# A change to a kernel

A Trainium2 kernel in Tile for eight cores. Each change is traced through the code before it is run; then its result is given, and at the end why.

## The inputs

From the reference program:

~~~python
kernel_name = 'mk_conv_preact_d2_conv_nchw256_r2_78ec61'
_drawn_inputs = setup_float32
def setup_float32(seed: int=0):
    np.random.seed(seed)
    _w = jnp.asarray
    def _rec_inputs():
        import jax
        import jax.numpy as jnp
        _gk = jax.random.key(0)
        x = -0.0003929 + 0.9999 * jax.random.normal(jax.random.fold_in(_gk, 1), (16, 128, 32, 32), jnp.float32)
        return x
    x = _rec_inputs()
    def _L0_conv_setup():
        import math
        import jax, jax.numpy as jnp
        from jax import lax
        import numpy as np
        DN = ('NCHW', 'OIHW', 'NCHW')
        key = jax.random.key(0)
        k0, k1, k2, k3, k4, k5 = jax.random.split(key, 6)
        n, c, h, w = (16, 128, 32, 32)
        x = jax.random.normal(k0, (n, c, h, w), jnp.float32)
        b1 = math.sqrt(3.0 / h)
        p1 = jax.random.uniform(k1, (h, c // 8), jnp.float32, -b1, b1)
        p3 = jax.random.normal(k2, (c, 1, 9, 9), jnp.float32) * 0.05
        p4 = jax.random.normal(k3, (c, 4, 5, 1), jnp.float32) * 0.05
        b5 = math.sqrt(3.0 / (c * w // 8))
        p5 = jax.random.uniform(k4, (c // 8, w, 1, 3 * c), jnp.float32, -b5, b5)
        p6 = jax.random.normal(k5, (c, 1, 1, 3), jnp.float32) * 0.3
        return {'x': x, 'p1': p1, 'p3': p3, 'p4': p4, 'p5': p5, 'p6': p6}
    _L0_conv_all = _L0_conv_setup()
    _L0_conv_in = {k: v for k, v in _L0_conv_all.items() if k in ('p1', 'p3', 'p4', 'p5', 'p6')}
    del _L0_conv_all
    def _L1_conv_setup():
        import jax, jax.numpy as jnp
        import numpy as np
        BN_EPS = 1e-05
        def _haar_details(x):
            B, C, H, W = x.shape
            xb = x.reshape(B, C, H // 2, 2, W // 2, 2)
            p = xb[:, :, :, 0, :, 0]
            q = xb[:, :, :, 0, :, 1]
            r = xb[:, :, :, 1, :, 0]
            s = xb[:, :, :, 1, :, 1]
            cH = (p + q - r - s) * 0.5
            cV = (p - q + r - s) * 0.5
            cD = (p - q - r + s) * 0.5
            return (cH, cV, cD)
        key = jax.random.key(0)
        k1, k2 = jax.random.split(key)
        B, C, H, W = (8, 128, 64, 64)
        x = jax.random.normal(k1, (B, C, H, W), dtype=jnp.float32)
        conv_w = jax.random.normal(k2, (C, 4 * C), dtype=jnp.float32) * (1.0 / np.sqrt(4 * C))
        gamma = jnp.ones((C,), dtype=jnp.float32)
        beta = jnp.zeros((C,), dtype=jnp.float32)
        return {'x': x, 'conv_w': conv_w, 'gamma': gamma, 'beta': beta}
    _L1_conv_all = _L1_conv_setup()
    _L1_conv_in = {k: v for k, v in _L1_conv_all.items() if k in ('conv_w', 'gamma', 'beta')}
    del _L1_conv_all
    return {'x': x, 'L0_conv_p1': _L0_conv_in['p1'], 'L0_conv_p3': _L0_conv_in['p3'], 'L0_conv_p4': _L0_conv_in['p4'], 'L0_conv_p5': _L0_conv_in['p5'], 'L0_conv_p6': _L0_conv_in['p6'], 'L1_conv_conv_w': _L1_conv_in['conv_w'], 'L1_conv_gamma': _L1_conv_in['gamma'], 'L1_conv_beta': _L1_conv_in['beta']}
def setup_float32(seed=0):
    import zlib
    import numpy as np
    out = dict(_drawn_inputs(seed))
    spreads = {'L1_conv_gamma': (1.0, 0.2), 'L1_conv_beta': (0.0, 0.1)}
    factors = {}
    for name, (base, spread) in spreads.items():
        noise = np.random.default_rng([zlib.crc32(name.encode()), seed]).standard_normal(out[name].shape)
        drawn = base * np.exp(spread * noise) if base else spread * noise
        out[name] = jnp.asarray(drawn.astype(out[name].dtype))
    for name, factor in factors.items():
        out[name] = (out[name] * factor).astype(out[name].dtype)
    return out
def setup_inputs():
    return {k: jnp.asarray(v).astype(jnp.bfloat16) for k, v in setup_float32(0).items()}
~~~

## The kernel

This version passes the check below.

~~~python
import numpy as np
import ml_dtypes
from concourse import mybir
import concourse.bass as bass
from concourse.libnrt import PhysicalAddress, get_dma_mask_from_physical, logical_to_physical_core_id
BF = mybir.dt.bfloat16
F32 = mybir.dt.float32
ALU = mybir.AluOpType
ACTF = mybir.ActivationFunctionType
G = [list(range(8))]
def input_shard_spec():
    s = ("core_a", "core_b", "hbm")
    return {
        "L0_conv_p3": (s, None, None, None),
        "L0_conv_p4": (s, None, None, None),
        "L0_conv_p6": (s, None, None, None),
    }
C_DM, C_GM, C_ID, C_B4, C_IP = 0, 8, 136, 264, 392
C_W = 520
Z_3, Z_4, Z_MK, Z_MC = 0, 128, 640, 768
Z_W = 770
def _consts():
    t = np.zeros((128, C_W), np.float32)
    q = np.arange(128)
    t[:, C_ID:C_ID + 128] = np.eye(128)
    t[:, C_B4:C_B4 + 128] = 0.25 * (q[:, None] // 4 == q[None, :] // 4)
    c_ = q % 32
    t[:, C_DM:C_DM + 8] = (c_[:, None] == np.arange(8)[None, :])
    t[:, C_GM:C_GM + 128] = -1.0 / 4096 * ((q[:, None] // 64 == c_[None, :] // 4) & (c_[None, :] < 8))
    t[:, C_IP:C_IP + 128] = np.eye(128).reshape(128, 8, 2, 8).transpose(0, 1, 3, 2).reshape(128, 128)
    z = np.zeros((128, Z_W), np.float32)
    z3 = z[:, Z_3:Z_3 + 128].reshape(128, 4, 2, 16)
    z4 = z[:, Z_4:Z_4 + 512].reshape(128, 4, 4, 2, 16)
    for c in range(2):
        for e in range(16):
            eh, el = divmod(e, 4)
            for e1 in range(16):
                dy, dz = e1 - e + 4, e1 - e + 2
                if 0 <= dy < 9:
                    z3[32 * el + c * 9 + dy, eh, c, e1] = 1.0
                if 0 <= dz < 5:
                    z4[32 * el + c * 5 + dz, eh, :, c, e1] = 1.0
    mk = np.repeat(q[:, None] // 16 == np.arange(8)[None, :], 16, axis=1)
    mc = (q[:, None] // 16) % 2 == np.arange(2)[None, :]
    z = np.concatenate([z3.reshape(128, 128), z4.reshape(128, 512), mk, mc], axis=1)
    return t.astype(ml_dtypes.bfloat16), z.astype(ml_dtypes.bfloat16)
def kernel(tc, ins, outs):
    nc = tc.nc
    out = outs[0]
    x = ins["x"]
    p1, p3, p4, p5, p6 = (ins["L0_conv_" + k] for k in ("p1", "p3", "p4", "p5", "p6"))
    conv_w, gamma, beta = (ins["L1_conv_" + k] for k in ("conv_w", "gamma", "beta"))
    V, S, P, T = nc.vector, nc.scalar, nc.gpsimd, nc.tensor
    SP, ACT = mybir.EngineType.SP, mybir.EngineType.Activation
    pid = nc.sync.partition_id()
    _c, _z = _consts()
    ctab = nc.inline_tensor(_c, "ctab")
    ztab = nc.inline_tensor(_z, "ztab")
    ENG = mybir.EngineType
    with tc.sbuf_pool(name="sb", bufs=1) as sb, tc.psum_pool(name="ps", bufs=7) as ps, \
            tc.manual_schedule(engines={ENG.PE, ENG.Activation, ENG.DVE, ENG.Pool, ENG.SP}):
        def pst(name):
            return ps.tile([128, 512], F32, name=name, tag="ps")
        wz = sb.tile([128, 512], BF, name="wz")
        V.memset(wz[:], 0.0)
        pwm = ps.tile([128, 512], F32, name="pwm", tag="pwm", bufs=1)
        def warm_pe(n):
            for _ in range(n):
                T.matmul(pwm[:], lhsT=wz[:, 0:128], rhs=wz[:], start=True, stop=True)
        warm_pe(6)
        cst = sb.tile([128, C_W], BF, name="cst")
        zt = sb.tile([128, Z_W], BF, name="zt")
        p1b = sb.tile([128, 32], BF, name="p1b")
        p3d = sb.tile([128, 2, 4, 4, 15], BF, name="p3d")
        p4d = sb.tile([128, 4, 32], BF, name="p4d")
        p3r = sb.tile([18, 8, 9], BF, name="p3r")
        p4r = sb.tile([10, 32], BF, name="p4r")
        xa = sb.tile([128, 2, 17, 64], BF, name="xa")
        xb = sb.tile([128, 2, 1024], BF, name="xb")
        p5s = sb.tile([128, 4, 384], BF, name="p5s")
        p6b = sb.tile([128, 2, 3], BF, name="p6b")
        Wd = sb.tile([128, 512], BF, name="Wd")
        gb_ = sb.tile([128, 2], BF, name="gb_")
        V.memset(p4d[:], 0.0)
        V.memset(p3d[:], 0.0)
        nc.sync.dma_start(out=zt[:], in_=ztab[:, :])
        nc.scalar.dma_start(out=p3r[:], in_=p3.rearrange("(b c) o dy dx -> (c o dy) b dx", c=2))
        nc.scalar.dma_start(out=p4r[:], in_=p4.rearrange("co (pr ci) dz o -> (ci dz o) (co pr)", ci=2))
        P.dma_start(out=p1b[:], in_=p1.rearrange("(hh hp) e -> hh (hp e)", hp=2).unsqueeze(0).broadcast_to([8, 16, 32]))
        for h in range(2):
            P.dma_start(out=p6b[:, h, :], in_=p6[8 * h:8 * h + 8].rearrange("c a b k -> c (a b k)").unsqueeze(0).broadcast_to([16, 8, 3]))
        def load_xa(h):
            src = x[:, bass.ds(pid * 16 + 8 * h, 8), :, :].rearrange("n c (hh hp) w -> (c hh) n (hp w)", hp=2)
            nc.sync.dma_start(out=xa[:, h, 0:16, :], in_=src)
        load_xa(0)
        nc.sync.dma_start(out=cst[:, 0:C_ID], in_=ctab[:, 0:C_ID])
        load_xa(1)
        p5v = p5.rearrange("e (jj w) o f -> jj w e (o f)", jj=4)
        for jj in range(4):
            nc.sync.dma_start(out=p5s[:, jj, :], in_=p5v[jj])
        nc.sync.dma_start(out=cst[:, C_ID:C_W], in_=ctab[:, C_ID:C_W])
        for i in range(2):
            nc.sync.dma_start(out=xb[:, i, :], in_=x[bass.ds(pid * 2 + i, 1), :, :, :].rearrange("n c h w -> c (n h w)"))
        nc.sync.dma_start(out=Wd[:], in_=conv_w[:, :])
        nc.sync.dma_start(out=gb_[:, 0:1], in_=gamma.rearrange("(c o) -> c o", o=1))
        nc.sync.dma_start(out=gb_[:, 1:2], in_=beta.rearrange("(c o) -> c o", o=1))
        ident = cst[:, C_ID:C_ID + 128]
        identp = cst[:, C_IP:C_IP + 128]
        eps = sb.tile([128, 1], F32, name="eps")
        V.memset(eps[:], 1e-5)
        V.memset(xa[:, :, 16, :], 1.0)
        warm = sb.tile([128, 1], F32, name="warm")
        S.activation(warm[:], eps[:], ACTF.Sqrt, bias=0.0, scale=1.0)
        t1s = sb.tile([128, 8, 17, 10], BF, name="t1s")
        P.memset(t1s[:, :, :, 0:10:9], 0.0)
        T4w = sb.tile([128, 32, 4, 16], BF, name="T4w")
        P.memset(T4w[:], 0.0)
        t4f = sb.tile([128, 2, 568], BF, name="t4f")
        P.memset(t4f[:, :, 544:568], 0.0)
        masks = sb.tile([128, 2], F32, name="masks")
        gb = sb.tile([128, 2, 34, 32], BF, name="gb")
        P.memset(gb[:, :, 0, :], 0.0)
        P.memset(gb[:, :, 33, :], 0.0)
        us = sb.tile([128, 2, 386], BF, name="us")
        P.memset(us[:, :, 0:386:385], 0.0)
        for q in range(4):
            V.tensor_copy(p3d[32 * q:32 * q + 18, :, q, :, 3:12], p3r[:].rearrange("k (h b) t -> k h b t", h=2))
        V.tensor_copy(masks[:], zt[:, Z_MC:Z_MC + 2])
        P1x = sb.tile([128, 2, 4, 2, 16], BF, name="P1x")
        def h_taps():
            for q in range(4):
                V.tensor_copy(p4d[32 * q:32 * q + 10, q, :], p4r[:])
            V.tensor_tensor(P1x[:].rearrange("p h b c e -> p h (b c) e"),
                            p1b[:].rearrange("p (h e) -> p h e", h=2).unsqueeze(2).broadcast_to([128, 2, 8, 16]),
                            zt[:, Z_MK:Z_MK + 128].rearrange("p (c e) -> p c e", c=8).unsqueeze(1).broadcast_to([128, 2, 8, 16]),
                            ALU.mult)
        T3c = sb.tile([128, 96, 16], BF, name="T3c")
        T3w = sb.tile([128, 96, 2, 16], BF, name="T3w")
        def t3_taps(bh):
            for ea in range(2):
                pt = pst("pt3")
                for e_ in range(2):
                    eb = 2 * ea + e_
                    for p in range(4):
                        T.matmul(pt[32 * p:32 * p + 32, 192 * e_:192 * e_ + 192], lhsT=zt[:, Z_3 + 32 * eb:Z_3 + 32 * eb + 32],
                                 rhs=p3d[:, bh].rearrange("p q b t -> p (q b) t")[:, :, p:p + 12], start=True, stop=True,
                                 tile_position=(0, 32 * p))
                (V.tensor_copy if ea and not bh else S.copy)(T3c[:, 48 * bh:48 * bh + 48, 8 * ea:8 * ea + 8],
                                                             pt[:, 0:384].rearrange("q (e t) -> q t e", e=8))
        def t3_masks(bh):
            for c in range(2):
                V.tensor_scalar(T3w[:, 48 * bh:48 * bh + 48, c, :], T3c[:, 48 * bh:48 * bh + 48, :], masks[:, c:1 + c], None, ALU.mult)
        T4c = sb.tile([128, 32, 16], BF, name="T4c")
        def t4_taps():
            pt4 = pst("pt4")
            for eb in range(4):
                T.matmul(pt4[:, 128 * eb:128 * eb + 128], lhsT=zt[:, Z_4 + 128 * eb:Z_4 + 128 * eb + 128],
                         rhs=p4d[:].rearrange("p q o -> p (q o)"), start=True, stop=True)
            V.tensor_copy(T4c[:], pt4[:].rearrange("q (e o) -> q o e", e=16))
            for h in range(2):
                for q in range(4):
                    (P if h or q < 2 else V).tensor_copy(T4w[32 * q:32 * q + 32, 16 * h:16 * h + 16, 3 - q, :],
                                                         T4c[32 * q:32 * q + 32, 16 * h:16 * h + 16])
        h_taps()
        t3_taps(0)
        t3_taps(1)
        t3_masks(0)
        red = sb.tile([128, 2, 16], BF, name="red")
        B4 = sb.tile([128, 128], F32, name="B4")
        B4n = sb.tile([128, 128], F32, name="B4n")
        Mw = sb.tile([128, 2, 16, 8], BF, name="Mw")
        D = sb.tile([128, 2, 3, 128], BF, name="D")
        def stat_matrices():
            P.tensor_copy(B4[:], cst[:, C_B4:C_B4 + 128])
        def channel_sums(h):
            with nc.allow_low_precision("sums of 64, averaged over 64 rows"):
                V.tensor_reduce(red[:, h, :], xa[:, h, 0:16, :], axis=mybir.AxisListType.X, op=ALU.add)
        mws = sb.tile([128, 16], F32, name="mws")
        def mean_weights(h, m):
            V.tensor_tensor(Mw[:, h], m.unsqueeze(2).broadcast_to([128, 16, 8]),
                            cst[:, C_DM:C_DM + 8].unsqueeze(1).broadcast_to([128, 16, 8]), ALU.mult)
        def channel_means(h):
            pg = pst("pg")
            T.matmul(pg[:, 0:16], lhsT=cst[:, C_GM:C_GM + 128], rhs=red[:, h, :], start=True, stop=True)
            mean_weights(h, pg[:, 0:16])
        def channel_means_pe(h):
            pg = pst("pg")
            for k in range(8):
                T.matmul(pg[:, 0:128], lhsT=cst[:, C_GM:C_GM + 128], rhs=xa[:, h, 0:16, 32 * (k // 4) + k % 4:32 * (k // 4) + 32:4],
                         start=(k == 0), stop=(k == 7))
            return pg
        def mean_weights_pe(h, pg):
            V.tensor_reduce(mws[:], pg[:, 0:128].rearrange("p (n j) -> p n j", j=8), axis=mybir.AxisListType.X, op=ALU.add)
            mean_weights(h, mws[:])
        p6f = sb.tile([128, 2, 3], F32, name="p6f")
        def diag():
            for h in range(2):
                for tap in range(3):
                    V.tensor_scalar(D[:, h, tap, :], identp, p6f[:, h, tap:tap + 1], None, ALU.mult)
        st6 = sb.tile([128, 2, 2, 6], F32, name="st6")
        mv = sb.tile([128, 2, 2], F32, name="mv")
        mi = sb.tile([128, 2, 2], F32, name="mi")
        ri = sb.tile([128, 2, 3], F32, name="ri")
        def stats_h(i, h):
            V.bn_stats(out=st6[:, i, h, :], in_=xb[:, i, 512 * h:512 * h + 512])
        def stats_a(i):
            V.bn_aggr(out=mv[:, i, :], in_=st6[:, i].rearrange("p h k -> p (h k)"))
            V.scalar_tensor_tensor(mv[:, i, 1:2], mv[:, i, 0:1], mv[:, i, 0:1], mv[:, i, 1:2], ALU.mult, ALU.add)
        def stats_b(i):
            pg = pst("pg")
            T.matmul(pg[:, 0:2], lhsT=B4[:], rhs=mv[:, i, :], start=True, stop=True)
            V.tensor_copy(mi[:, i, :], pg[:, 0:2])
            V.scalar_tensor_tensor(ri[:, i, 0:1], mi[:, i, 0:1], mi[:, i, 0:1], mi[:, i, 1:2], ALU.mult, ALU.subtract)
        def stats_c(i):
            S.activation(ri[:, i, 0:1], ri[:, i, 0:1], ACTF.Sqrt, bias=eps[:], scale=-1.0)
        def normalize(i):
            V.reciprocal(ri[:, i, 1:2], ri[:, i, 0:1])
            V.tensor_scalar(gb[:, i, 1:33, :].rearrange("p a b -> p (a b)"), xb[:, i, :], mi[:, i, 0:1], ri[:, i, 1:2],
                            ALU.subtract, ALU.mult)
            V.tensor_scalar(ri[:, i, 2:3], ri[:, i, 1:2], 1.0 / float(np.sqrt(384.0)), None, ALU.mult)
        i75 = sb.tile([128, 128], BF, name="i75")
        i25 = sb.tile([128, 128], BF, name="i25")
        ihp = sb.tile([128, 128], BF, name="ihp")
        ihm = sb.tile([128, 128], BF, name="ihm")
        def scaled_identities(ts):
            for t_, v_ in ts:
                V.tensor_scalar(t_[:], ident, v_, None, ALU.mult)
        t3s = sb.tile([128, 8, 17, 8], BF, name="t3s")
        t4s = t4f[:, :, 0:544].rearrange("q h (j n c) -> q h j n c", j=4, c=8)
        uone = sb.tile([128, 2, 384], BF, name="uone")
        t6s = sb.tile([128, 8, 2, 8, 3, 2], BF, name="t6s")
        def stage1(h):
            for k2 in range(2):
                pt = pst("pt1")
                for k in range(2):
                    for hp in range(2):
                        for p in range(4):
                            T.matmul(pt[32 * p:32 * p + 32, 136 * k:136 * k + 136],
                                     lhsT=P1x[:, hp, 2 * k2 + k, :, :].rearrange("q c e -> q (c e)"),
                                     rhs=xa[:, h, :, hp * 32 + p:hp * 32 + 32:4], start=(hp == 0), stop=(hp == 1),
                                     tile_position=(0, 32 * p))
                pr = 4 * h + 2 * k2
                S.copy(t1s[:, pr:pr + 2, :, 1:9].rearrange("q b n j -> q (b n) j"),
                       pt[:, 0:272].rearrange("q (n j) -> q n j", j=8))
        def stage3(h):
            for k2 in range(2):
                pt = pst("pt3b")
                for k in range(2):
                    pair = 4 * h + 2 * k2 + k
                    for d in range(3):
                        T.matmul(pt[:, 136 * k:136 * k + 136],
                                 lhsT=T3w[:, 12 * pair + 4 * d:12 * pair + 4 * d + 4, :, :].rearrange("q t c e -> q (t c e)"),
                                 rhs=t1s[:, pair, :, d:d + 8], start=(d == 0), stop=(d == 2))
                pr = 4 * h + 2 * k2
                S.copy(t3s[:, pr:pr + 2].rearrange("q b n j -> q (b n j)"), pt[:, 0:272])
        def stage4(h):
            for k2 in range(2):
                pt = pst("pt4b")
                for k in range(4):
                    co = 8 * h + 4 * k2 + k
                    for pr in range(2):
                        for jp in range(2):
                            T.matmul(pt[64 * jp:64 * jp + 64, 68 * k:68 * k + 68],
                                     lhsT=T4w[:, 2 * co + pr, :, :].rearrange("q p e -> q (p e)"),
                                     rhs=t3s[:, 2 * (co // 4) + pr, :, jp:8:2].rearrange("q n j -> q j n"),
                                     start=(pr == 0), stop=(pr == 1), tile_position=(0, 64 * jp))
                S.copy(t4s[:, h, :, :, 4 * k2:4 * k2 + 4].rearrange("q j n c -> q (j n) c"),
                       pt[:, 0:272].rearrange("q (c n) -> q n c", c=4))
        def stage5_one(h):
            pu1 = pst("pu1")
            for jj in range(4):
                T.matmul(pu1[32 * jj:32 * jj + 32, 0:384], lhsT=t4f[:, h, 136 * jj + 128:136 * jj + 160], rhs=p5s[:, jj, :],
                         start=True, stop=True, tile_position=(0, 32 * jj))
            S.copy(uone[:, h], pu1[:, 0:384])
        pus = []
        def stage5(h):
            pu = pst("pu")
            for jj in range(4):
                T.matmul(pu[:, 0:384], lhsT=t4s[:, h, jj, 0:16, :].rearrange("q n c -> q (n c)"),
                         rhs=p5s[:, jj, :], start=(jj == 0), stop=False)
            pus.append(pu)
        def shift(h):
            pu = pus[h]
            T.matmul(pu[:, 0:384], lhsT=Mw[:, h].rearrange("q n c -> q (n c)"), rhs=uone[:, h], start=False, stop=True)
        def shift_evac(h):
            S.copy(us[:, h, 1:385], pus[h][:, 0:384])
        pt6s = []
        def stage6(h):
            for k in range(3):
                pt = pst("pt6")
                for tap in range(3):
                    T.matmul(pt[:, 0:128], lhsT=us[:, h, k + tap:k + tap + 382:3], rhs=D[:, h, tap, :],
                             start=(tap == 0), stop=(tap == 2))
                pt6s.append(pt)
        def stage6_evac(h):
            for k in range(3):
                S.copy(t6s[:, :, h, :, k, :], pt6s[3 * h + k][:, 0:128].rearrange("p (s c i) -> p s c i", s=8, c=8))
        Wt = sb.tile([128, 5, 128], BF, name="Wt")
        pws = []
        def l1_weights():
            pw = pst("pw")
            T.matmul(pw[:, 0:128], lhsT=Wd[:, 0:128], rhs=ident, start=True, stop=True)
            pws.append(pw)
            pw = pst("pw")
            signs = [(1, 1, 1), (1, -1, -1), (-1, 1, -1), (-1, -1, 1)]
            for f in range(4):
                for j in range(3):
                    T.matmul(pw[:, 128 * f:128 * f + 128], lhsT=Wd[:, 128 * (j + 1):128 * (j + 2)],
                             rhs=(ihp if signs[f][j] > 0 else ihm)[:], start=(j == 0), stop=(j == 2))
            pws.append(pw)
        def l1_weights_evac():
            S.copy(Wt[:, 0, :], pws[0][:, 0:128])
            S.copy(Wt[:, 1:5, :].rearrange("p a b -> p (a b)"), pws[1][:])
        t4_taps()
        stage1(0)
        P.tensor_copy(p6f[:], p6b[:])
        stat_matrices()
        P.tensor_scalar(B4n[:], B4[:], 1.0 / 1024.0, None, ALU.mult)
        pm0 = channel_means_pe(0)
        t3_masks(1)
        stage3(0)
        stage1(1)
        stage4(0)
        mean_weights_pe(0, pm0)
        channel_sums(1)
        diag()
        stage3(1)
        stats_h(0, 0)
        stage5(0)
        channel_means(1)
        stage5_one(0)
        stage4(1)
        stats_h(0, 1)
        stats_a(0)
        stats_h(1, 0)
        shift(0)
        shift_evac(0)
        stage5_one(1)
        stage5(1)
        shift(1)
        shift_evac(1)
        stage6(0)
        stats_b(0)
        stage6_evac(0)
        stats_c(0)
        stats_h(1, 1)
        stage6(1)
        stage6_evac(1)
        stats_a(1)
        normalize(0)
        stats_b(1)
        stats_c(1)
        scaled_identities(((ihp, 0.5), (ihm, -0.5)))
        normalize(1)
        l1_weights()
        scaled_identities(((i75, 0.75), (i25, 0.25)))
        l1_weights_evac()
        t6r = sb.tile([128, 8, 96], BF, name="t6r")
        with tc.collective(replica_groups=G, shared_outs=[t6r[:]], sems=1) as cc:
            (recv,) = cc.sems
            inc = cc.remote_dma_broadcast_einops(t6r[:], t6s[:].rearrange("p s h c k i -> p s (h c k i)"), remote_sem=recv,
                                                 rearrange="R p S f -> S p R f")
            cc.wait_inc(recv, inc, acquire=[t6r[:]])
        gf = sb.tile([128, 2], F32, name="gf")
        V.tensor_copy(gf[:], gb_[:])
        x1 = sb.tile([128, 2, 1024], BF, name="x1")
        sq = sb.tile([128, 2, 1024], BF, name="sq")
        sm = sb.tile([128, 2, 2, 2], F32, name="sm")
        gz = sb.tile([128, 2, 1024], BF, name="gz")
        def out0(i, hf):
            pt = pst("po")
            for k in range(3):
                T.matmul(pt[:], lhsT=t6r[:].rearrange("p r f -> p (r f)")[:, 2 * k + i:768:6],
                         rhs=gb[:, i, 16 * hf + k:16 * hf + k + 16, :].rearrange("p a b -> p (a b)"),
                         start=(k == 0), stop=(k == 2))
            return pt
        def residual(i, hf, pt):
            sl = slice(512 * hf, 512 * hf + 512)
            V.scalar_tensor_tensor(x1[:, i, sl], pt[:], ri[:, i, 2:3], xb[:, i, sl], ALU.mult, ALU.add, accum_out=sm[:, i, hf, 0:1])
            S.activation(sq[:, i, sl], x1[:, i, sl], ACTF.Square, accum_out=sm[:, i, hf, 1:2])
        m2 = [sb.tile([128, 2], F32, name="m2%d" % i) for i in range(2)]
        nv = [sb.tile([128, 2], F32, name="nv%d" % i) for i in range(2)]
        def gn2_a(i):
            pm = pst("pm")
            for hf in range(2):
                T.matmul(pm[:, 0:2], lhsT=B4n[:], rhs=sm[:, i, hf, :], start=(hf == 0), stop=(hf == 1))
            V.tensor_copy(m2[i][:], pm[:, 0:2])
            V.scalar_tensor_tensor(nv[i][:, 0:1], m2[i][:, 0:1], m2[i][:, 0:1], m2[i][:, 1:2], ALU.mult, ALU.subtract)
        def gn2_b(i):
            S.activation(nv[i][:, 0:1], nv[i][:, 0:1], ACTF.Sqrt, bias=eps[:], scale=-1.0)
        def gn2_c(i):
            V.reciprocal(nv[i][:, 1:2], nv[i][:, 0:1])
            V.tensor_scalar(gz[:, i, :], x1[:, i, :], m2[i][:, 0:1], nv[i][:, 1:2], ALU.subtract, ALU.mult)
        zq = sb.tile([128, 2, 16, 18], BF, name="zq")
        U = sb.tile([128, 2, 16, 32], BF, name="U")
        ys = {}
        bst = sb.tile([128, 4, 6], F32, name="bst")
        pzs = {}
        def l1_z(i):
            pz = pst("pz")
            gv = gz[:, i, :].rearrange("p (a ap b bp) -> p a ap b bp", a=16, ap=2, bp=2)
            for f in range(4):
                T.matmul(pz[:, 0:256], lhsT=Wt[:, 1 + f, :], rhs=gv[:, :, f // 2, :, f % 2], start=(f == 0), stop=(f == 3))
            pzs[i] = pz[:, 0:256].rearrange("p (a b) -> p a b", a=16)
            S.activation(zq[:, i, :, 1:17], pzs[i], ACTF.Copy, scale=0.25)
            S.activation(zq[:, i, :, 0:18:17], pzs[i][:, :, 0:16:15], ACTF.Copy, scale=0.25)
        def l1_u(i):
            for b in range(2):
                V.scalar_tensor_tensor(U[:, i, :, b:32:2], pzs[i], 0.75, zq[:, i, :, 2 * b:2 * b + 16], ALU.mult, ALU.add)
        def l1_y0(i):
            for hf in range(2):
                py = pst("py")
                ys[(i, hf)] = py
                T.matmul(py[:], lhsT=Wt[:, 0, :], rhs=gz[:, i, 512 * hf:512 * hf + 512], start=True, stop=False)
        def l1_bn(i, hf):
            V.bn_stats(out=bst[:, 2 * i + hf, :], in_=ys[(i, hf)][:])
        def l1_y(i, hf):
            py = ys[(i, hf)]
            pyv = py[:].rearrange("p (a r b) -> p r a b", r=2, b=32)
            c0 = 8 * hf
            for a in range(2):
                T.matmul(pyv[:, a], lhsT=i75[:], rhs=U[:, i, c0:c0 + 8, :], start=False, stop=False)
            for a in ((0, 1) if hf else (1, 0)):
                lo, hi = max(c0 - 1 + 2 * a, 0), min(c0 + 7 + 2 * a, 16)
                d = lo - (c0 - 1 + 2 * a)
                T.matmul(pyv[:, a, d:d + hi - lo], lhsT=i25[:], rhs=U[:, i, lo:hi, :], start=False, stop=False)
                if hi - lo < 8:
                    e, s_ = (0, 0) if a == 0 else (7, 15)
                    T.matmul(pyv[:, a, e:e + 1], lhsT=i25[:], rhs=U[:, i, s_:s_ + 1, :], start=False, stop=True)
        pos = [out0(i, hf) for i in range(2) for hf in range(2)]
        residual(0, 0, pos[0])
        residual(0, 1, pos[1])
        residual(1, 0, pos[2])
        residual(1, 1, pos[3])
        gn2_a(0)
        gn2_b(0)
        warm_pe(3)
        gn2_c(0)
        gn2_a(1)
        gn2_b(1)
        l1_z(0)
        l1_y0(0)
        gn2_c(1)
        l1_u(0)
        l1_z(1)
        l1_y(0, 0)
        l1_y(0, 1)
        l1_u(1)
        l1_y0(1)
        l1_bn(0, 0)
        l1_bn(0, 1)
        l1_y(1, 0)
        l1_bn(1, 0)
        l1_y(1, 1)
        l1_bn(1, 1)
        bsa = sb.tile([128, 8, 24], F32, name="bsa")
        with tc.collective(replica_groups=G, shared_outs=[bsa[:]], sems=1) as cc:
            (recv,) = cc.sems
            inc = cc.remote_dma_broadcast_einops(bsa[:], bst[:].rearrange("p a b -> p (a b)"), remote_sem=recv,
                                                 repeat="R p f -> S p R f")
            cc.wait_inc(recv, inc, acquire=[bsa[:]])
        bmv = sb.tile([128, 2], F32, name="bmv")
        V.bn_aggr(out=bmv[:], in_=bsa[:].rearrange("p r k -> p (r k)"))
        ab = sb.tile([128, 2], F32, name="ab")
        tmp = sb.tile([128, 2], F32, name="tmp")
        S.activation(tmp[:, 0:1], bmv[:, 1:2], ACTF.Sqrt, bias=eps[:], scale=1.0)
        V.reciprocal(tmp[:, 1:2], tmp[:, 0:1])
        V.tensor_tensor(ab[:, 0:1], tmp[:, 1:2], gf[:, 0:1], ALU.mult)
        nmean = sb.tile([128, 1], F32, name="nmean")
        V.tensor_scalar(nmean[:], bmv[:, 0:1], -1.0, None, ALU.mult)
        V.scalar_tensor_tensor(ab[:, 1:2], ab[:, 0:1], nmean[:], gf[:, 1:2], ALU.mult, ALU.add)
        ry = sb.tile([128, 2048], BF, name="ry")
        fin = sb.tile([128, 2048], BF, name="fin")
        fins, bigs, cols = [], [], []
        x1f = x1[:].rearrange("p i f -> p (i f)")
        def yslice(o, w):
            return ys[(o // 1024, o // 512 % 2)][:, o % 512:o % 512 + w]
        V.tensor_scalar(ry[:, 1536:2048], yslice(1536, 512), ab[:, 0:1], ab[:, 1:2], ALU.mult, ALU.add)
        for o, w in ((0, 256), (256, 256), (512, 512), (1024, 512)):
            S.activation(ry[:, o:o + w], yslice(o, w), ACTF.Relu, bias=ab[:, 1:2], scale=ab[:, 0:1])
            V.tensor_tensor(fin[:, o:o + w], ry[:, o:o + w], x1f[:, o:o + w], ALU.add)
            if o == 256:
                V.scalar_tensor_tensor(fin[:, 1536:2048], ry[:, 1536:2048], 0.0, x1f[:, 1536:2048], ALU.max, ALU.add)
        o = 0
        for k, w in enumerate((256,) * 8):
            bigs.append(sb.tile([128, 7, w], BF, name="big%d" % k))
            fins.append(fin[:, o:o + w])
            cols.append((o // 1024, slice(o % 1024, o % 1024 + w)))
            o += w
        with tc.collective(replica_groups=G, shared_outs=[b_[:] for b_ in bigs], sems=len(bigs)) as cc:
            recvs = cc.sems
            for arm in tc.SwitchCoreId([mybir.EngineType.Pool], n=512):
                lg = arm.logical
                r = lg % 8
                dph = logical_to_physical_core_id(lg - r, arm.node_id_4, trn_type="TRN2")
                pa = PhysicalAddress.from_phys(dph)
                m = get_dma_mask_from_physical(arm.pa.phys, dph)
                if r == 0:
                    cc.wait_entry_barrier(synchronizes=[])
                for k in range(len(bigs)):
                    if r:
                        cc.remote_dma(bigs[k][:, r - 1], fins[k], remote_sem=recvs[k], pid=pa.pnc, routing_id=pa.rid,
                                      dma_engine_mask=m)
                    else:
                        cc.wait_inc(recvs[k], 80, acquire=[bigs[k][:]])
        ov = out.rearrange("(r i) c h w -> i c r (h w)", i=2)
        own = pid == 0
        def store_own(lo, hi):
            i, o = divmod(lo, 1024)
            nc.sync.dma_start(out=ov[i][:, 0, o:o + hi - lo], in_=fin[:, lo:hi], cond=own)
        def store_others(k):
            i, sl = cols[k]
            nc.sync.dma_start(out=ov[i][:, 1:8, sl], in_=bigs[k][:], cond=own)
        store_own(0, 256)
        store_own(256, 512)
        store_own(512, 1024)
        store_own(1536, 2048)
        store_others(0)
        store_own(1024, 1536)
        for k in range(1, 8):
            store_others(k)
~~~

## The check

Each version is built for the chip and then run in the instruction-level simulator with its race detector on. The run must end, and the outputs must be finite and agree with the reference within bounds. A version can fail by a data race, a semaphore race, a deadlock, NaN or inf, wrong values, a read of memory that it has not written, or a refusal by the build. The simulator fills memory that was never written with NaN and refuses most reads of bytes that still belong to an earlier tile. Tile gives a tile its slot at its first write; tiles of one tag take their slots in the order in which the code first writes them, while other ready work may be reordered; a deadlock over slots is found when the kernel is built.

## Change 1, to the kernel above

~~~diff
--- before.py
+++ after.py
@@ -182,7 +182,7 @@
         def channel_means(h):
             pg = pst("pg")
             T.matmul(pg[:, 0:16], lhsT=cst[:, C_GM:C_GM + 128], rhs=red[:, h, :], start=True, stop=True)
-            mean_weights(h, pg[:, 0:16])
+            return pg
         def channel_means_pe(h):
             pg = pst("pg")
             for k in range(8):
@@ -193,10 +193,9 @@
             V.tensor_reduce(mws[:], pg[:, 0:128].rearrange("p (n j) -> p n j", j=8), axis=mybir.AxisListType.X, op=ALU.add)
             mean_weights(h, mws[:])
         p6f = sb.tile([128, 2, 3], F32, name="p6f")
-        def diag():
-            for h in range(2):
-                for tap in range(3):
-                    V.tensor_scalar(D[:, h, tap, :], identp, p6f[:, h, tap:tap + 1], None, ALU.mult)
+        def diag(h):
+            for tap in range(3):
+                V.tensor_scalar(D[:, h, tap, :], identp, p6f[:, h, tap:tap + 1], None, ALU.mult)
         st6 = sb.tile([128, 2, 2, 6], F32, name="st6")
         mv = sb.tile([128, 2, 2], F32, name="mv")
         mi = sb.tile([128, 2, 2], F32, name="mi")
@@ -205,18 +204,23 @@
             V.bn_stats(out=st6[:, i, h, :], in_=xb[:, i, 512 * h:512 * h + 512])
         def stats_a(i):
             V.bn_aggr(out=mv[:, i, :], in_=st6[:, i].rearrange("p h k -> p (h k)"))
+        def stats_e2(i):
             V.scalar_tensor_tensor(mv[:, i, 1:2], mv[:, i, 0:1], mv[:, i, 0:1], mv[:, i, 1:2], ALU.mult, ALU.add)
+        pbs = []
         def stats_b(i):
             pg = pst("pg")
             T.matmul(pg[:, 0:2], lhsT=B4[:], rhs=mv[:, i, :], start=True, stop=True)
-            V.tensor_copy(mi[:, i, :], pg[:, 0:2])
-            V.scalar_tensor_tensor(ri[:, i, 0:1], mi[:, i, 0:1], mi[:, i, 0:1], mi[:, i, 1:2], ALU.mult, ALU.subtract)
+            pbs.append(pg)
+        def stats_v(i):
+            pg = pbs[i]
+            V.tensor_scalar(mi[:, i, 0:1], pg[:, 0:1], -1.0, None, ALU.mult)
+            V.scalar_tensor_tensor(mi[:, i, 1:2], pg[:, 0:1], mi[:, i, 0:1], pg[:, 1:2], ALU.mult, ALU.add)
         def stats_c(i):
-            S.activation(ri[:, i, 0:1], ri[:, i, 0:1], ACTF.Sqrt, bias=eps[:], scale=-1.0)
+            S.activation(ri[:, i, 0:1], mi[:, i, 1:2], ACTF.Sqrt, bias=eps[:], scale=1.0)
         def normalize(i):
             V.reciprocal(ri[:, i, 1:2], ri[:, i, 0:1])
             V.tensor_scalar(gb[:, i, 1:33, :].rearrange("p a b -> p (a b)"), xb[:, i, :], mi[:, i, 0:1], ri[:, i, 1:2],
-                            ALU.subtract, ALU.mult)
+                            ALU.add, ALU.mult)
             V.tensor_scalar(ri[:, i, 2:3], ri[:, i, 1:2], 1.0 / float(np.sqrt(384.0)), None, ALU.mult)
         i75 = sb.tile([128, 128], BF, name="i75")
         i25 = sb.tile([128, 128], BF, name="i25")
@@ -271,7 +275,9 @@
             for jj in range(4):
                 T.matmul(pu1[32 * jj:32 * jj + 32, 0:384], lhsT=t4f[:, h, 136 * jj + 128:136 * jj + 160], rhs=p5s[:, jj, :],
                          start=True, stop=True, tile_position=(0, 32 * jj))
-            S.copy(uone[:, h], pu1[:, 0:384])
+            return pu1
+        def one_evac(h, pu1):
+            (S.copy if h else V.tensor_copy)(uone[:, h], pu1[:, 0:384])
         pus = []
         def stage5(h):
             pu = pst("pu")
@@ -323,36 +329,45 @@
         stage4(0)
         mean_weights_pe(0, pm0)
         channel_sums(1)
-        diag()
+        stats_h(0, 0)
+        stats_h(0, 1)
         stage3(1)
-        stats_h(0, 0)
         stage5(0)
-        channel_means(1)
-        stage5_one(0)
+        pm1 = channel_means(1)
+        po0 = stage5_one(0)
         stage4(1)
-        stats_h(0, 1)
         stats_a(0)
-        stats_h(1, 0)
+        mean_weights(1, pm1[:, 0:16])
+        stats_e2(0)
+        one_evac(0, po0)
+        stats_b(0)
         shift(0)
         shift_evac(0)
-        stage5_one(1)
+        stats_h(1, 0)
+        stats_v(0)
+        diag(0)
+        diag(1)
+        po1 = stage5_one(1)
         stage5(1)
+        one_evac(1, po1)
+        stats_c(0)
         shift(1)
         shift_evac(1)
+        stats_h(1, 1)
+        stats_a(1)
+        scaled_identities(((ihp, 0.5),))
+        stats_e2(1)
+        scaled_identities(((ihm, -0.5),))
         stage6(0)
-        stats_b(0)
         stage6_evac(0)
-        stats_c(0)
-        stats_h(1, 1)
         stage6(1)
         stage6_evac(1)
-        stats_a(1)
         normalize(0)
         stats_b(1)
+        stats_v(1)
         stats_c(1)
-        scaled_identities(((ihp, 0.5), (ihm, -0.5)))
+        l1_weights()
         normalize(1)
-        l1_weights()
         scaled_identities(((i75, 0.75), (i25, 0.25)))
         l1_weights_evac()
         t6r = sb.tile([128, 8, 96], BF, name="t6r")
@@ -384,13 +399,12 @@
             pm = pst("pm")
             for hf in range(2):
                 T.matmul(pm[:, 0:2], lhsT=B4n[:], rhs=sm[:, i, hf, :], start=(hf == 0), stop=(hf == 1))
-            V.tensor_copy(m2[i][:], pm[:, 0:2])
-            V.scalar_tensor_tensor(nv[i][:, 0:1], m2[i][:, 0:1], m2[i][:, 0:1], m2[i][:, 1:2], ALU.mult, ALU.subtract)
+            V.tensor_scalar(m2[i][:, 0:1], pm[:, 0:1], -1.0, None, ALU.mult)
+            V.scalar_tensor_tensor(m2[i][:, 1:2], pm[:, 0:1], m2[i][:, 0:1], pm[:, 1:2], ALU.mult, ALU.add)
         def gn2_b(i):
-            S.activation(nv[i][:, 0:1], nv[i][:, 0:1], ACTF.Sqrt, bias=eps[:], scale=-1.0)
+            P.tensor_scalar(nv[i][:, 1:2], m2[i][:, 1:2], 1e-5, -0.5, ALU.add, ALU.pow)
         def gn2_c(i):
-            V.reciprocal(nv[i][:, 1:2], nv[i][:, 0:1])
-            V.tensor_scalar(gz[:, i, :], x1[:, i, :], m2[i][:, 0:1], nv[i][:, 1:2], ALU.subtract, ALU.mult)
+            V.tensor_scalar(gz[:, i, :], x1[:, i, :], m2[i][:, 0:1], nv[i][:, 1:2], ALU.add, ALU.mult)
         zq = sb.tile([128, 2, 16, 18], BF, name="zq")
         U = sb.tile([128, 2, 16, 32], BF, name="U")
         ys = {}
@@ -462,25 +476,34 @@
         bmv = sb.tile([128, 2], F32, name="bmv")
         V.bn_aggr(out=bmv[:], in_=bsa[:].rearrange("p r k -> p (r k)"))
         ab = sb.tile([128, 2], F32, name="ab")
-        tmp = sb.tile([128, 2], F32, name="tmp")
-        S.activation(tmp[:, 0:1], bmv[:, 1:2], ACTF.Sqrt, bias=eps[:], scale=1.0)
-        V.reciprocal(tmp[:, 1:2], tmp[:, 0:1])
-        V.tensor_tensor(ab[:, 0:1], tmp[:, 1:2], gf[:, 0:1], ALU.mult)
-        nmean = sb.tile([128, 1], F32, name="nmean")
-        V.tensor_scalar(nmean[:], bmv[:, 0:1], -1.0, None, ALU.mult)
-        V.scalar_tensor_tensor(ab[:, 1:2], ab[:, 0:1], nmean[:], gf[:, 1:2], ALU.mult, ALU.add)
+        rb = sb.tile([128, 2], F32, name="rb")
+        P.tensor_scalar(rb[:, 0:1], bmv[:, 1:2], 1e-5, -0.5, ALU.add, ALU.pow)
+        V.scalar_tensor_tensor(rb[:, 1:2], bmv[:, 0:1], -1.0, gf[:, 0:1], ALU.mult, ALU.mult)
+        V.tensor_tensor(ab[:, 0:1], rb[:, 0:1], gf[:, 0:1], ALU.mult)
+        V.scalar_tensor_tensor(ab[:, 1:2], rb[:, 1:2], rb[:, 0:1], gf[:, 1:2], ALU.mult, ALU.add)
         ry = sb.tile([128, 2048], BF, name="ry")
         fin = sb.tile([128, 2048], BF, name="fin")
         fins, bigs, cols = [], [], []
         x1f = x1[:].rearrange("p i f -> p (i f)")
         def yslice(o, w):
             return ys[(o // 1024, o // 512 % 2)][:, o % 512:o % 512 + w]
-        V.tensor_scalar(ry[:, 1536:2048], yslice(1536, 512), ab[:, 0:1], ab[:, 1:2], ALU.mult, ALU.add)
-        for o, w in ((0, 256), (256, 256), (512, 512), (1024, 512)):
+        def relu(o, w):
             S.activation(ry[:, o:o + w], yslice(o, w), ACTF.Relu, bias=ab[:, 1:2], scale=ab[:, 0:1])
+        def add(o, w):
             V.tensor_tensor(fin[:, o:o + w], ry[:, o:o + w], x1f[:, o:o + w], ALU.add)
-            if o == 256:
-                V.scalar_tensor_tensor(fin[:, 1536:2048], ry[:, 1536:2048], 0.0, x1f[:, 1536:2048], ALU.max, ALU.add)
+        def affine(o, w):
+            V.tensor_scalar(ry[:, o:o + w], yslice(o, w), ab[:, 0:1], ab[:, 1:2], ALU.mult, ALU.add)
+        relu(0, 256)
+        affine(1536, 256)
+        add(0, 256)
+        relu(256, 256)
+        affine(1792, 256)
+        add(256, 256)
+        relu(512, 512)
+        V.scalar_tensor_tensor(fin[:, 1536:2048], ry[:, 1536:2048], 0.0, x1f[:, 1536:2048], ALU.max, ALU.add)
+        add(512, 512)
+        relu(1024, 512)
+        add(1024, 512)
         o = 0
         for k, w in enumerate((256,) * 8):
             bigs.append(sb.tile([128, 7, w], BF, name="big%d" % k))
~~~

### Trace

1. Hunks in order.
 - `channel_means` returns `pg` (PSUM tag "ps").
 - `diag` takes `h`.
 - `stats_a` is split, with `stats_e2` taking the second half. `stats_b` keeps only its matmul and appends to `pbs`. `stats_v` writes `mi` from PSUM.
 - `stats_c` reads `mi[:, i, 1:2]` with scale 1. `normalize` adds.
 - `stage5_one` returns `pu1`, and `one_evac` copies it on V or S.
 - The call list is reordered.
 - `gn2_a` writes `m2` from PSUM. `gn2_b` becomes a Pool pow. `gn2_c` adds.
 - The batch-norm tail uses `rb` and a Pool pow.
 - The final loop becomes `relu`, `add` and `affine` calls.

2. Slots of tag "ps", 7 buffers, in first-write order: pt3 1-4, pt4 5, pt1 6-7, pm0 8, pt3b 9-10, pt1 11-12, pt4b 13-14, pt3b 15-16, pu(0) 17, pm1 18, po0 19, pt4b 20-21, pbs[0] 22, po1 23, pu(1) 24, pt6 25-30, pbs[1] 31, pw 32-33. Can a held tile block the PE? If the slots rotated strictly, tile 24 would need tile 17, whose last reader `shift_evac(0)` stands before `stage5(1)`. Tile 25 would need 18, read by `mean_weights(1, pm1[:, 0:16])`, earlier. Tile 26 would need 19, read by `one_evac(0, po0)`, earlier. Tile 29 would need 22, read by `stats_v(0)`, earlier. Just before `shift(0)` the live set is 17, 18, 19, 20, 21 and 22, which is six of seven. No slot cycle appears.

3. Cross-engine order around `shift(0)`. The PE runs `stats_b(0)` and then `shift(0)`. `stats_b(0)` needs `mv` from V's `stats_a(0)` and `stats_e2(0)`. `shift(0)` needs `uone[:, 0]` from V's `one_evac(0, po0)` and `Mw[:, 0]` from `mean_weights_pe(0, pm0)`. All the V work needed stands before those calls and waits on earlier PE matmuls and the xb and cst DMAs. `stats_v(0)` waits on `stats_b(0)`, already issued. `shift(1)` needs `one_evac(1, po1)` on S, which follows `shift_evac(0)` and needs only `stage5_one(1)`. `stage6(0)` reads D after `diag(0)` and `diag(1)`, whose `p6f` Pool wrote early. There is no wait cycle.

4. Accumulation flags: `stage5(0)` leaves pu(0) open with `stop=False`, and `shift(0)` closes it. Matmuls issued in between go to other live tiles, hence other banks, so no start in pu(0)'s bank clears its written bits. That closes the question.

5. Arithmetic of `stats_v`. Column 0 of `mi` becomes -mean, and column 1 becomes `pg0 * (-mean) + pg1`, which is E2 - mean². `stats_c` takes sqrt(var + eps) with scale 1.0. `normalize` computes `(xb + (-mean)) * rstd`. The signs agree with the old form, where var was negated and scale was -1.0. `gn2` has the same algebra, with pow(-0.5) replacing sqrt and reciprocal.

6. Are the operands of that new instruction legal? The line is `V.scalar_tensor_tensor(mi[:, i, 1:2], pg[:, 0:1], mi[:, i, 0:1], pg[:, 1:2], ALU.mult, ALU.add)`. The argument order, as in `residual` with `pt[:], ri[:, i, 2:3], xb[:, i, sl]`, is out, in0, scalar, in1. So in0 is `pg[:, 0:1]` and in1 is `pg[:, 1:2]`. Both are tensor operands, and both lie in one PSUM tile made by `pst("pg")`. The pointer scalar is `mi[:, i, 0:1]` in SBUF. The Trainium skill, "PSUM — Partial Sum Buffer", says a VectorE instruction may take at most one tensor input from PSUM. With two, the chip reads the second as zeros without reporting anything, and pointer scalars are exempt. Width 1 does not turn in1 into a pointer scalar; it sits in the tensor position.

7. Did the passing code avoid this? Its version first ran `V.tensor_copy(mi[:, i, :], pg[:, 0:2])` and then took all three inputs from `mi` in SBUF. `gn2_a` likewise copied `pm` to `m2[i]`. Other mixed uses, such as `l1_u` with `pzs[i]` and `zq`, and `residual` with `pt` and `xb`, have one PSUM tensor each. The new `gn2_a` repeats the pattern with `pm[:, 0:1]` and `pm[:, 1:2]`. That makes four illegal instructions, for i = 0 and 1 in each place.

8. What would follow if the build let them through? With in1 as zeros, the value is -mean². The group mean over 4096 near-normal samples is about 0.016, so -mean² is about -2.4e-4. Adding 1e-5 leaves a negative argument for Sqrt in most groups, which would give NaN. If the simulator reads both operands in full, the values are right. The Trainium skill does not say whether the compiler's verifier tests this rule; its "report no error" speaks of the chips. The operand form itself breaks a stated hardware rule, visible statically from the access patterns.

9. Pool pow: `P.tensor_scalar(nv[i][:, 1:2], m2[i][:, 1:2], 1e-5, -0.5, ALU.add, ALU.pow)` touches SBUF only, so the no-PSUM rule holds. `m2[i][:, 1:2]` is written by V in `gn2_a` first. `nv[i][:, 0:1]` is no longer written or read. The Trainium skill does not say whether Pool offers pow. `bmv` in the tail is likewise SBUF.

10. Tail: `rb[:, 1:2]` = -mean·gamma, and `ab[:, 1:2]` = -mean·gamma·rstd + beta, which is right. `gf` has both columns copied from `gb_`.

11. Final calls: `affine(1536, 256)` and `affine(1792, 256)` fill `ry[:, 1536:2048]` before the max/add over 512 columns. The relus cover 0-256, 256-512, 512-1024 and 1024-1536, each followed by its `add`. So `fin` is complete for all eight 256-wide pieces. S reads `ys[(0,0)]`, `ys[(0,1)]` and `ys[(1,0)]`, and V reads `ys[(1,1)]`, in separate banks.

12. `l1_weights()` now precedes `normalize(1)`. `ihp` and `ihm` are written by V before `stage6(0)`. Tiles 32 and 33 reuse 25 and 26, evacuated in `stage6_evac(0)`. `i75` and `i25` are written before `l1_y`. Nothing is read unwritten.

13. Weighing: dependencies, slots, flags and algebra close. The fault that stands is the pair of PSUM tensor inputs in `stats_v` and `gn2_a`, present on every schedule. The earliest place to meet it is the build, as an operand the hardware rules do not allow; behind that comes NaN from a zeroed second operand. A pass remains possible only if neither build nor simulator applies the rule. The forecast is a refusal at build.

Verdict before the run: the build refuses it (chance of passing: 30 in 100).

### Result

The version was refused by the build.

~~~text
AssertionError: tensor_scalar on nc.gpsimd: op0=add and op1=pow must each be one of bypass, add, subtract, mult, max, min, is_equal, is_gt, is_ge, is_le, is_lt, the Pool engine's TENSOR_SCALAR op set (neuron-cc: NCC_IXCG966 "Instruction engine check failed (Pool)"; a bit-vector op pair is a Vector-engine-only form there, NCC_IBIR766). not_equal and the bit-vector ops run on nc.vector.tensor_scalar; divide, pow, mod and abs_max on neither engine's tensor_scalar
~~~

## Trying a fix

The message refuses `tensor_scalar` on `nc.gpsimd` with op0=add and op1=pow: pow is outside the Pool set and is on neither engine's `tensor_scalar`, so moving it to V cannot help. The change put it into `gn2_b`, called twice, and into the tail line writing `rb[:, 0:1]`; step 9 left it open. A repair can form 1/sqrt(var + 1e-5) otherwise: Sqrt on S with bias `eps[:]`, then V's reciprocal, as the passing kernel did. The positive-variance form can stay. Step 6's separate fault needs mending too: `stats_v` and `gn2_a` give VectorE two PSUM tensors. Negating both columns into SBUF leaves (-mean, -E2); `pg0 * (-mean) - (-E2)` is the variance with one PSUM tensor and no added instruction.

~~~diff
--- before.py
+++ after.py
@@ -214,6 +214,6 @@
         def stats_v(i):
             pg = pbs[i]
-            V.tensor_scalar(mi[:, i, 0:1], pg[:, 0:1], -1.0, None, ALU.mult)
-            V.scalar_tensor_tensor(mi[:, i, 1:2], pg[:, 0:1], mi[:, i, 0:1], pg[:, 1:2], ALU.mult, ALU.add)
+            V.tensor_scalar(mi[:, i, :], pg[:, 0:2], -1.0, None, ALU.mult)
+            V.scalar_tensor_tensor(mi[:, i, 1:2], pg[:, 0:1], mi[:, i, 0:1], mi[:, i, 1:2], ALU.mult, ALU.subtract)
         def stats_c(i):
             S.activation(ri[:, i, 0:1], mi[:, i, 1:2], ACTF.Sqrt, bias=eps[:], scale=1.0)
@@ -400,9 +400,10 @@
             for hf in range(2):
                 T.matmul(pm[:, 0:2], lhsT=B4n[:], rhs=sm[:, i, hf, :], start=(hf == 0), stop=(hf == 1))
-            V.tensor_scalar(m2[i][:, 0:1], pm[:, 0:1], -1.0, None, ALU.mult)
-            V.scalar_tensor_tensor(m2[i][:, 1:2], pm[:, 0:1], m2[i][:, 0:1], pm[:, 1:2], ALU.mult, ALU.add)
+            V.tensor_scalar(m2[i][:], pm[:, 0:2], -1.0, None, ALU.mult)
+            V.scalar_tensor_tensor(m2[i][:, 1:2], pm[:, 0:1], m2[i][:, 0:1], m2[i][:, 1:2], ALU.mult, ALU.subtract)
         def gn2_b(i):
-            P.tensor_scalar(nv[i][:, 1:2], m2[i][:, 1:2], 1e-5, -0.5, ALU.add, ALU.pow)
+            S.activation(nv[i][:, 0:1], m2[i][:, 1:2], ACTF.Sqrt, bias=eps[:], scale=1.0)
         def gn2_c(i):
+            V.reciprocal(nv[i][:, 1:2], nv[i][:, 0:1])
             V.tensor_scalar(gz[:, i, :], x1[:, i, :], m2[i][:, 0:1], nv[i][:, 1:2], ALU.add, ALU.mult)
         zq = sb.tile([128, 2, 16, 18], BF, name="zq")
@@ -478,5 +479,6 @@
         ab = sb.tile([128, 2], F32, name="ab")
         rb = sb.tile([128, 2], F32, name="rb")
-        P.tensor_scalar(rb[:, 0:1], bmv[:, 1:2], 1e-5, -0.5, ALU.add, ALU.pow)
+        S.activation(rb[:, 1:2], bmv[:, 1:2], ACTF.Sqrt, bias=eps[:], scale=1.0)
+        V.reciprocal(rb[:, 0:1], rb[:, 1:2])
         V.scalar_tensor_tensor(rb[:, 1:2], bmv[:, 0:1], -1.0, gf[:, 0:1], ALU.mult, ALU.mult)
         V.tensor_tensor(ab[:, 0:1], rb[:, 0:1], gf[:, 0:1], ALU.mult)
~~~

No pow remains, and each variance instruction takes one tensor from PSUM and one from SBUF. Sqrt with `eps[:]` and reciprocal are forms the passing kernel used. In the tail, `rb[:, 1:2]` holds the square root until the reciprocal has read it, then takes -mean·gamma. No tile is added. The remaining risk is a fault in the reordered middle that the early refusal hid, though its slot and engine orders close on recount. A pass is likely. Chance of passing: 87 in 100.

The patched version passed the check.

The pass confirms that Sqrt on S with `eps[:]` and V's reciprocal replace the refused `pow`; the patched version was not run on a chip. The patch cures the fault and keeps the positive variance and the reordering. It gives up the Pool power, so S and V take that work back. The rewrite of `stats_v` and `gn2_a` ran only together with it and is not proven needed for the check. No printed line is left to mend.

## Why change 1 failed

The rule that decides the case comes from the message: both ops of a Pool `tensor_scalar` must be in the instruction's own op set, and `add` being there does not admit the pair. Before the change, `Sqrt` on `S` followed by `V.reciprocal` kept the inverse square root out of `tensor_scalar` altogether.

On a chip. The build refuses this version, so no program exists and nothing reaches a chip.

The trace in hindsight. The forecast came out right by a wrong cause. Step 9 reached the refused form but left open whether Pool offers `pow`; the message settles that for `tensor_scalar`.

Step 13 is false where it says "The fault that stands is the pair of PSUM tensor inputs": the reported fault is the op pair. Its "only if neither build nor simulator applies the rule" is false too, since the `pow` lines refuse the build regardless.

Step 2 is false where it counts six live tiles just before `shift(0)`. In code order tiles 18 to 21 have had their last reads by then, in `mean_weights(1, pm1[:, 0:16])`, `one_evac(0, po0)` and the copies of `stage4(1)`, so only 17 and 22 are still to be read. Its finding that no slot cycle appears is not touched by this.

The four instructions with two PSUM tensor inputs in steps 6 and 7 do break a stated skill rule. `stats_v(0)` and `gn2_a(0)` stand before `gn2_b(0)` in code order, yet the assertion names `pow`; whether a later check would refuse them was not run. The patched version has one PSUM tensor input in each place.

To carry over. When arithmetic moves to another engine, check each ALU op against that engine's op set for that exact instruction: here `add` is allowed in Pool's `tensor_scalar` and `pow` is not. An open doubt about an op's support should be weighed in the forecast, even beside another suspected fault.
